# A change to a kernel

A Trainium2 kernel in Tile for eight cores. Each change is traced through the code before it is run; then its result is given, and at the end why.

## The inputs

From the reference program:

~~~python
kernel_name = 'mk_early_fusion_d1_tok_img1024_r4_e53ca8'
~~~

The reference program's inputs, by name, type and shape, before any split over the cores:

~~~text
x: bfloat16 [16, 3, 96, 96]
txt: bfloat16 [16, 32, 256]
L0_tok_cls_token: bfloat16 [1, 1, 256]
L0_tok_cls_pos_embedding: bfloat16 [1, 1, 256]
L0_tok_ln1_g: bfloat16 [768]
L0_tok_ln1_b: bfloat16 [768]
L0_tok_W: bfloat16 [768, 256]
L0_tok_bias: bfloat16 [256]
L0_tok_ln2_g: bfloat16 [256]
L0_tok_ln2_b: bfloat16 [256]
L0_attn_wq: bfloat16 [256, 256]
L0_attn_wk: bfloat16 [256, 256]
L0_attn_wv: bfloat16 [256, 256]
L0_attn_wo: bfloat16 [256, 256]
L0_ffn_gate_w: bfloat16 [8, 256]
L0_ffn_beta: bfloat16 [8]
L0_ffn_gate_proj_w: bfloat16 [8, 256, 512]
L0_ffn_up_proj_w: bfloat16 [8, 256, 512]
L0_ffn_down_proj_w: bfloat16 [8, 512, 256]
L0_ffn_shared_gate_w: bfloat16 [1, 256, 512]
L0_ffn_shared_up_w: bfloat16 [1, 256, 512]
L0_ffn_shared_down_w: bfloat16 [1, 512, 256]
~~~

## The kernel

This version passes the check below.

~~~python
import numpy as np
import concourse.bass as bass
import concourse.tile as tile
from concourse import mybir
from concourse.kernels.custom_comms.operand import DstId, remote_transfer
from concourse.libnrt import PhysicalAddress, get_dma_mask_from_physical, logical_to_physical_core_id
ACT = mybir.ActivationFunctionType
ALU = mybir.AluOpType
AX = mybir.AxisListType
BF = mybir.dt.bfloat16
F32 = mybir.dt.float32
FH = mybir.dt.float16
T = 69
NP = 36
EPS = 1e-5
def input_shard_spec():
    eight = ("core_a", "core_b", "hbm")
    return {"x": (eight, None, None, None), "txt": (eight, None, None)}
def _tables():
    bf = mybir.dt.np(BF)
    def pack(items, rows):
        cols, parts, pos = {}, [], 0
        for name, arr in items:
            full = np.zeros((rows, arr.shape[1]), np.float32)
            full[: arr.shape[0]] = arr
            cols[name] = (pos, arr.shape[1])
            parts.append(full)
            pos += arr.shape[1]
        return np.concatenate(parts, 1), cols
    eye = np.eye(128, dtype=np.float32)
    rot = np.zeros((128, 128), np.float32)
    for i in range(0, 128, 2):
        rot[i + 1, i] = -1.0
        rot[i, i + 1] = 1.0
    m8 = np.zeros((128, 8), np.float32)
    for h in range(8):
        m8[16 * h : 16 * h + 16, h] = 1
    rep = np.zeros((16, 2, 3, 112), np.float32)
    for s_ in range(2):
        for c in range(3):
            for p in range(16):
                rep[p, s_, c, 64 * s_ + 16 * c + p] = 1
    ca, cola = pack([("M8", m8), ("IR", np.concatenate([eye, rot], 1))], 128)
    selh = np.zeros((2, 77, T), np.float32)
    for b in range(2):
        selh[b, 68, 0:NP] = 1
        selh[b, 64, NP] = selh[b, 65, NP] = 1
        for i in range(32):
            selh[b, 32 * b + i, 37 + i] = 1
    selg = np.zeros((77, 100), np.float32)
    selg[67] = 1
    selb = np.zeros((77, 100), np.float32)
    selb[66] = 1
    selt = np.zeros((77, 8), np.float32)
    for i in range(8):
        selt[69 + i, i] = 1
    seqpos = np.concatenate([np.arange(1, 37), [0], np.arange(37, 69)])
    mq = np.where(seqpos[None, :] > seqpos[:, None], -1e30, 0.0).astype(np.float32)
    mk = np.ascontiguousarray(mq.T)
    omega = 1.0 / 10000.0 ** (np.arange(64, dtype=np.float64) / 63)
    y, x = np.meshgrid(np.arange(6), np.arange(6), indexing="ij")
    y = y.reshape(-1)[:, None] * omega[None]
    x = x.reshape(-1)[:, None] * omega[None]
    pe = np.concatenate([np.sin(x), np.cos(x), np.sin(y), np.cos(y)], 1).astype(np.float32)
    pet = np.zeros((T, 256), np.float32)
    pet[:NP] = pe
    cb, colb = pack(
        [("SELH0", selh[0]), ("SELH1", selh[1]), ("SELG", selg), ("SELB", selb), ("SELT", selt), ("MQ", mq), ("MK", mk)], 77)
    freqs = 1.0 / 10000.0 ** (np.arange(0, 16, 2, dtype=np.float64) / 16)
    ang = seqpos[:, None] * freqs[None, :]
    cos = np.repeat(np.cos(ang), 2, axis=1).T
    sin = np.repeat(np.sin(ang), 2, axis=1).T
    cs = np.stack([np.tile(cos, (8, 1)), np.tile(sin, (8, 1))], 1)
    cs = np.concatenate([cs.reshape(128, -1), eye[:, :T]], 1)
    return rep.reshape(16, -1).astype(bf), ca.astype(bf), cola, cb.astype(bf), colb, cs.astype(np.float32), pet
def _to_rank0(arm, buf, src, sem):
    rank = arm.logical % 8
    node = arm.node_id_4 & 1
    first = (arm.logical - rank) % 128
    here = logical_to_physical_core_id(first + rank, node, trn_type="TRN2")
    there = logical_to_physical_core_id(first, node, trn_type="TRN2")
    pa = PhysicalAddress.from_phys(there)
    return remote_transfer(
        dst_ids=[DstId(rid=pa.rid, pnc=pa.pnc)],
        dma_engine_mask=get_dma_mask_from_physical(here, there),
        remote_sem=sem,
        src=src,
        dst=buf[:, rank],
    )
def _arrivals(arm):
    node = arm.node_id_4 & 1
    phys = [logical_to_physical_core_id(i, node, trn_type="TRN2") for i in range(8)]
    return sum(get_dma_mask_from_physical(p, phys[0]).bit_count() for p in phys[1:])
def kernel(tc, ins, outs):
    nc = tc.nc
    rep, ca, cola, cb_, colb, cs, pet = _tables()
    rdram = nc.inline_tensor(rep, name="ktab_r")
    adram = nc.inline_tensor(ca, name="ktab_a")
    bdram = nc.inline_tensor(cb_, name="ktab_b")
    fdram = nc.inline_tensor(cs, name="ktab_f")
    pdram = nc.inline_tensor(pet, name="ktab_p")
    mm = nc.tensor.matmul
    V_, A_, G_ = nc.vector, nc.scalar, nc.gpsimd
    def bc(ap, shape):
        return ap.broadcast_to(shape)
    with tc.sbuf_pool(name="sb", bufs=1) as sb:
        def S(shape, name, dt=BF):
            return sb.tile(shape, dt, name=name)
        X = S([112, 2, 36, 16], "X")
        Wt = S([112, 8, 256], "Wt")
        gb1 = S([16, 2, 48], "gb1")
        R = S([16, 2, 3, 112], "R")
        A = S([128, ca.shape[1]], "A")
        B = S([77, cb_.shape[1]], "B")
        CSt = S([128, 3, T], "CSt", F32)
        tt = S([77, 256], "tt")
        betab = S([T, 8], "betab")
        dum = S([128, 512], "dum")
        ones = S([128, 1], "ones")
        V_.memset(X[32:64], 0.0)
        V_.memset(dum[:], 0.0)
        V_.memset(ones[:], 1.0)
        V_.memset(Wt[32:64], 0.0)
        pe0 = S([T, 256], "pe0", F32)
        def load_x(eng, b, c):
            eng.dma_start(
                out=X[16 * c : 16 * c + 16, b].rearrange("p (g w) j -> p g (w j)", w=6),
                in_=ins["x"][b, c].rearrange("(h p) w -> p h w", p=16),
            )
        Wsrc = ins["L0_tok_W"][:, :].rearrange("(p s q c) d -> s c p q d", p=16, s=2, q=8, c=3)
        def load_w(eng, s, c):
            eng.dma_start(out=Wt[64 * s + 16 * c : 64 * s + 16 * c + 16], in_=Wsrc[s, c])
        nc.gpsimd.dma_start(out=gb1[:, 0], in_=ins["L0_tok_ln1_g"][:].rearrange("(p f) -> p f", p=16))
        nc.gpsimd.dma_start(out=gb1[:, 1], in_=ins["L0_tok_ln1_b"][:].rearrange("(p f) -> p f", p=16))
        nc.gpsimd.dma_start(out=R[:].rearrange("p s c d -> p (s c d)"), in_=rdram[:, :])
        load_x(nc.gpsimd, 0, 2)
        load_x(nc.gpsimd, 1, 2)
        load_x(nc.sync, 0, 0)
        load_x(nc.scalar, 0, 1)
        load_x(nc.sync, 1, 0)
        load_x(nc.scalar, 1, 1)
        load_w(nc.sync, 0, 0)
        load_w(nc.scalar, 0, 1)
        load_w(nc.sync, 1, 0)
        load_w(nc.scalar, 1, 1)
        load_w(nc.sync, 0, 2)
        load_w(nc.scalar, 1, 2)
        nc.scalar.dma_start(out=B[:], in_=bdram[:, :])
        nc.scalar.preload_act_table_set("natural_log_exp_and_others")
        nc.gpsimd.dma_start(out=A[:], in_=adram[:, :])
        nc.gpsimd.dma_start(out=tt[66:67], in_=ins["L0_tok_bias"][:].unsqueeze(0))
        nc.gpsimd.dma_start(out=tt[67:68], in_=ins["L0_tok_ln2_g"][:].unsqueeze(0))
        nc.gpsimd.dma_start(out=tt[68:69], in_=ins["L0_tok_ln2_b"][:].unsqueeze(0))
        nc.gpsimd.dma_start(out=tt[65:66], in_=ins["L0_tok_cls_pos_embedding"][0])
        nc.gpsimd.dma_start(out=tt[64:65], in_=ins["L0_tok_cls_token"][0])
        nc.sync.dma_start(out=tt[0:64], in_=ins["txt"][:, :, :].rearrange("b t d -> (b t) d"))
        nc.sync.dma_start(out=pe0[:], in_=pdram[:, :])
        wraw = {}
        for n in "kqvo":
            wraw[n] = S([128, 2, 256], "wraw_" + n)
            nc.sync.dma_start(out=wraw[n][:], in_=ins["L0_attn_w" + n][:, :].rearrange("(o p) i -> p o i", p=128))
        nc.gpsimd.dma_start(out=CSt[:].rearrange("p a t -> p (a t)"), in_=fdram[:, :])
        nc.gpsimd.dma_start(out=tt[69:77], in_=ins["L0_ffn_gate_w"][:, :])
        nc.gpsimd.dma_start(out=betab[:], in_=ins["L0_ffn_beta"][:].partition_broadcast(T))
        wg, wu, wd = [], [], []
        for e in range(9):
            if e == 0:
                gsrc, usrc, dsrc = (ins["L0_ffn_shared_%s_w" % n][0] for n in ("gate", "up", "down"))
            else:
                gsrc, usrc, dsrc = (ins["L0_ffn_%s_proj_w" % n][e - 1] for n in ("gate", "up", "down"))
            g = S([128, 2, 512], "wg%d" % e)
            u = S([128, 2, 512], "wu%d" % e)
            d = S([128, 4, 256], "wd%d" % e)
            nc.sync.dma_start(out=g[:], in_=gsrc.rearrange("(k p) m -> p k m", p=128))
            nc.sync.dma_start(out=u[:], in_=usrc.rearrange("(k p) m -> p k m", p=128))
            nc.sync.dma_start(out=d[:], in_=dsrc.rearrange("(m p) h -> p m h", p=128))
            wg.append(g)
            wu.append(u)
            wd.append(d)
        def ka(name, rows=128):
            p, n = cola[name]
            return A[0:rows, p : p + n]
        def kb(name, rows=77):
            p, n = colb[name]
            return B[0:rows, p : p + n]
        I128 = ka("IR")[:, 0:128]
        IR = ka("IR")
        I69 = ka("IR", T)[:, 0:T]
        I69F = CSt[0:T, 2]
        epsc = S([128, 1], "epsc", F32)
        V_.memset(epsc[:], EPS)
        mhalf = S([T, 1], "mhalf", F32)
        V_.memset(mhalf[:], -0.5)
        onef = S([1, 1], "onef", F32)
        V_.memset(onef[:], 1.0)
        V = [S([T, 16, 17], "V%d" % b, FH) for b in range(2)]
        every = [S([T, 8, 256], "every%d" % b) for b in range(2)]
        GX = S([112, 2, 36, 8], "GX")
        GL = S([112, 2, 36, 8], "GL")
        X2 = S([112, 2, 36, 8], "X2")
        I128F = S([128, 128], "I128F", F32)
        t2T = S([128, 2, 128], "t2T", F32)
        varT = S([128, 128], "varT", F32)
        V_.memset(t2T[:], 0.0)
        V_.memset(varT[:], 1.0)
        M8 = S([128, 8, T], "M8", FH)
        for b in range(2):
            G_.memset(V[b][:], 1.0)
            G_.memset(every[b][:], 0.0)
        with tc.psum_pool(name="pa", bufs=1) as ps:
            def P1(shape, name):
                return ps.tile(shape, F32, name=name, tag="one", bufs=7)
            man = tc.manual_schedule(engines={mybir.EngineType.PE, mybir.EngineType.DVE, mybir.EngineType.Activation})
            man.__enter__()
            def rstd_of(out, var, eps, power=-0.5):
                A_.activation(out, var, ACT.Ln, bias=eps)
                A_.activation(out, out, ACT.Exp, scale=power)
            def dummy(n):
                for i in range(n):
                    mm(dps[:, 0:256], lhsT=dum[:, 0:128], rhs=dum[:, 0:256], start=True, stop=True)
            dps = ps.tile([128, 512], F32, name="dps", tag="acc", bufs=1)
            dummy(16)
            gbp = P1([112, 2, 8], "gbp")
            gbv = gb1[:].rearrange("p i (s q c) -> p i s q c", s=2, c=3)
            for s_ in range(2):
                for c in range(3):
                    mm(gbp[:], lhsT=R[:, s_, c], rhs=gbv[:, :, s_, :, c], start=(s_ + c == 0), stop=(s_ + c == 3))
            gbb = S([112, 2, 8], "gbb")
            gbf = S([112, 8], "gbf", F32)
            V_.tensor_copy(gbb[:], gbp[:])
            V_.tensor_copy(gbf[:], gbp[:, 0])
            for b in range(2):
                V_.tensor_copy(X[64:112, b, :, 0:8], X[0:48, b, :, 8:16])
            V_.tensor_tensor(GX[:], X[:, :, :, 0:8], bc(gbb[:, 0:1].unsqueeze(1), [112, 2, 36, 8]), op=ALU.mult)
            for k in range(8):
                V_.scalar_tensor_tensor(
                    GL[:, :, :, k], X[:, :, :, k], gbf[:, k : k + 1], GX[:, :, :, k], op0=ALU.mult, op1=ALU.subtract
                )
            A_.activation(X2[:], X[:, :, :, 0:8], ACT.Square)
            G_.tensor_copy(I128F[:], I128)
            gct = P1([128, 2, 2], "gct")
            dummy(3)
            for c in range(2):
                for k in range(8):
                    mm(gct[:, c], lhsT=Wt[:, k, 128 * c : 128 * c + 128], rhs=gbb[:, :, k],
                       start=(c == 0 and k == 0), stop=False, skip_group_check=True)
            sB = P1([128, 2, 2, 36], "sB")
            for i, src in ((0, X), (1, X2)):
                for k in range(8):
                    mm(sB[:, i], lhsT=bc(ones[0:112], [112, 128]), rhs=src[:, :, :, k], start=(k == 0), stop=(k == 7))
            zt = P1([128, 2, 2, 36], "zt")
            for c in range(2):
                for k in range(8):
                    mm(zt[:, c], lhsT=Wt[:, k, 128 * c : 128 * c + 128], rhs=GX[:, :, :, k],
                       start=(c == 0 and k == 0), stop=False, skip_group_check=True)
            for c in range(2):
                mm(gct[:, c, 1:2], lhsT=tt[64:69, 128 * c : 128 * c + 128], rhs=kb("SELB")[64:69, 0:1],
                   start=False, stop=(c == 1), skip_group_check=True)
            for c in range(2):
                for k in range(8):
                    mm(zt[:, c], lhsT=Wt[:, k, 128 * c : 128 * c + 128], rhs=GL[:, :, :, k],
                       start=False, stop=(c == 1 and k == 7), skip_group_check=True)
            g2 = P1([100, 256], "g2")
            mm(g2[:], lhsT=kb("SELG")[64:69], rhs=tt[64:69], start=True, stop=True)
            hpt = P1([T, 2, 256], "hpt")
            hp = hpt[:]
            for b in range(2):
                mm(hp[:, b], lhsT=kb("SELH%d" % b)[0:69], rhs=tt[0:69], start=True, stop=True, skip_group_check=True)
            gcs = S([128, 2, 2], "gcs", F32)
            negmu = S([128, 72], "negmu", F32)
            musq = S([128, 72], "musq", F32)
            std1 = S([128, 72], "std1", F32)
            v0 = S([128, 2, 72], "v0", F32)
            epst = S([100, 1], "epst", F32)
            def flat(ap):
                return ap.rearrange("p b t -> p (b t)")
            def toks(t):
                return t[:].rearrange("p (b t) -> p b t", b=2)[:, :, 0:36]
            vT = toks(varT)
            V_.tensor_scalar(negmu[:], flat(sB[:, 0]), -1.0 / 768, None, op0=ALU.mult)
            A_.activation(musq[:], flat(sB[:, 0]), ACT.Square, scale=1.0 / 768)
            V_.scalar_tensor_tensor(
                vT, sB[:, 1], 1.0 / 768, musq[:].rearrange("p (b t) -> p b t", b=2), op0=ALU.mult, op1=ALU.subtract
            )
            A_.activation(std1[:].rearrange("p (b t) -> p b t", b=2), vT, ACT.Ln, bias=epsc[:])
            A_.activation(std1[:], std1[:], ACT.Exp, scale=0.5)
            V_.tensor_copy(gcs[:], gct[:])
            for c in range(2):
                V_.tensor_scalar(v0[:, c], negmu[:], gcs[:, c, 0:1], None, op0=ALU.mult)
            for c in range(2):
                V_.scalar_tensor_tensor(v0[:, c], std1[:], gcs[:, c, 1:2], v0[:, c], op0=ALU.mult, op1=ALU.add)
            for c in range(2):
                V_.tensor_tensor(
                    t2T[:, c].rearrange("p (b t) -> p b t", b=2)[:, :, 0:36],
                    v0[:, c].rearrange("p (b t) -> p b t", b=2), zt[:, c], op=ALU.add,
                )
            wqk = S([128, 2, 2, 2, 2, 128], "wqk")
            wv = S([128, 2, 256], "wv")
            wo = S([128, 2, 256], "wo")
            gT = S([128, 2, 8], "gT")
            def prep_qk(i, ic, copy):
                p = P1([128, 2, 2, 128], "wp")
                for o in range(2):
                    mm(p[:, o], lhsT=wraw["qk"[i]][:, o, 128 * ic : 128 * ic + 128], rhs=IR, start=True, stop=True)
                copy(wqk[:, ic, i], p[:].rearrange("p o r d -> p r o d"))
            def prep_vo(n, dst, copy):
                p = P1([128, 2, 256], "wp")
                for ic in range(2):
                    for o in range(2):
                        mm(
                            p[:, ic, 128 * o : 128 * o + 128],
                            lhsT=wraw[n][:, o, 128 * ic : 128 * ic + 128],
                            rhs=I128,
                            start=True,
                            stop=True,
                        )
                copy(dst[:], p[:])
            def acopy(out, in_):
                A_.activation(out, in_, ACT.Copy)
            h = [S([T, 256], "h%d" % b, F32) for b in range(2)]
            bst = S([100, 6], "bst", F32)
            mv2 = S([100, 2], "mv2", F32)
            rs2 = S([100, 1], "rs2", F32)
            t3 = S([100, 256], "t3", F32)
            g2s = S([100, 256], "g2s", F32)
            A_.activation(g2s[:], g2[:], ACT.Copy)
            prep_qk(1, 0, acopy)
            dummy(2)
            t2p = P1([100, 257], "t2p")
            mm(t2p[:, 256:257], lhsT=varT[:, 0:100], rhs=I128F[:, 0:1], start=True, stop=True)
            for c in range(2):
                mm(t2p[:, 128 * c : 128 * c + 128], lhsT=t2T[:, c, 0:100], rhs=I128F[:], start=True, stop=True)
            for b in range(2):
                V_.tensor_tensor(h[b][:], hp[:, b], pe0[:], op=ALU.add)
            V_.tensor_scalar(epst[:], t2p[:, 256:257], EPS, EPS, op0=ALU.add, op1=ALU.mult)
            V_.bn_stats(bst[:], t2p[:, 0:256])
            V_.bn_aggr(mv2[:], bst[:])
            rstd_of(rs2[:], mv2[:, 1:2], epst[:])
            V_.scalar_tensor_tensor(t3[:], t2p[:, 0:256], mv2[:, 0:1], g2s[:], op0=ALU.subtract, op1=ALU.mult)
            prep_qk(1, 1, acopy)
            G_.tensor_copy(M8[:], bc(ka("M8").unsqueeze(2), [128, 8, T]))
            def LN2(b):
                lo = 64 * b
                V_.scalar_tensor_tensor(
                    h[b][0:36], t3[lo : lo + 36], rs2[lo : lo + 36], h[b][0:36], op0=ALU.mult, op1=ALU.add
                )
            norms, live = {}, {}
            def LNS(src, name, b):
                LNT(src, name, b)
                LNR(name, b)
            def LNT(src, name, b):
                st = S([T, 6], "%sst_%d" % (name, b), F32)
                mv = S([T, 2], "%smv_%d" % (name, b), F32)
                rs = S([T, 1], "%srs_%d" % (name, b), F32)
                norms[name, b] = mv, rs
                V_.bn_stats(st[:], src[:])
                V_.bn_aggr(mv[:], st[:])
            def LNR(name, b, pool=False):
                mv, rs = norms[name, b]
                if pool:
                    V_.tensor_scalar(mv[:, 1:2], mv[:, 1:2], EPS, None, op0=ALU.add)
                    G_.tensor_tensor(rs[:], mv[:, 1:2], mhalf[:], op=ALU.pow)
                else:
                    rstd_of(rs[:], mv[:, 1:2], epsc[0:T])
            def LNA(dst, src, name, b):
                mv, rs = norms[name, b]
                V_.tensor_scalar(dst[:], src[:], mv[:, 0:1], rs[:], op0=ALU.subtract, op1=ALU.mult)
            def FLIP(key, src, n):
                p = live[key] = P1([128, n, T], "flip")
                for k in range(n):
                    mm(p[:, k], lhsT=src[:, 128 * k : 128 * k + 128], rhs=I69F, start=True, stop=True)
            def vcopy(out, in_):
                V_.tensor_copy(out, in_)
            def SPLIT(dst, key, copy=None):
                p = live[key]
                (copy or acopy)(dst[:, 0], p[:])
                V_.tensor_tensor(dst[:, 1], p[:], dst[:, 0], op=ALU.subtract)
            two = range(2)
            xnw = [S([128, 2, 2, T], "xn%d" % b, FH) for b in two]
            xn = [t[:, 0] for t in xnw]
            cbr = [S([128, 8, 70], "cbr%d" % b, FH) for b in two]
            xc = [S([128, 8, 2, 70], "xc%d" % b, FH) for b in two]
            h1 = [S([T, 256], "h1_%d" % b, F32) for b in two]
            xa = [S([T, 256], "xa_%d" % b, F32) for b in two]
            xf = [S([T, 256], "xf_%d" % b, F32) for b in two]
            xaT = [S([128, 2, 2, T], "xaT%d" % b, FH) for b in two]
            rc = [S([128, 2, 4, T], "rc_%d" % b, F32) for b in two]
            qkT = [S([128, 2, 2, T], "qkT%d" % b, FH) for b in two]
            kx = [S([128, 2, 8, T], "kx%d" % b, FH) for b in two]
            negmax = [S([T, 4, 4], "negmax_%d" % b) for b in two]
            PT = [S([T, 4, 4, T], "PT_%d" % b, FH) for b in two]
            On = [S([T, 2, 128], "On_%d" % b, F32) for b in two]
            OT = [S([128, 2, 2, T], "OT_%d" % b, FH) for b in two]
            rec = [S([T, 2, 8], "rec_%d" % b, F32) for b in two]
            def QK(b):
                for r in range(2):
                    qk = live["qk", b, r] = P1([128, 4, T], "qk")
                    for i in (1, 0):
                        for o in range(2):
                            for k in range(2):
                                mm(
                                    qk[:, i * 2 + o],
                                    lhsT=wqk[:, k, i, r, o, :],
                                    rhs=xaT[b][:, 0, k],
                                    start=(k == 0),
                                    stop=(k == 1),
                                )
            def VV(b):
                vp = P1([T, 256], "vp")
                for w in range(2):
                    for k in range(2):
                        mm(vp[:], lhsT=xaT[b][:, w, k], rhs=wv[:, k, :], start=(k + w == 0), stop=(k + w == 2))
                A_.activation(V[b][:, :, 0:16], vp[:].rearrange("t (h d) -> t h d", h=16), ACT.Copy)
            def RC(b, r):
                V_.tensor_tensor(rc[b][:, r], live["qk", b, r][:], bc(CSt[:, r : r + 1], [128, 4, T]), op=ALU.mult)
            def RA(b):
                V_.tensor_tensor(qkT[b][:].rearrange("p i o t -> p (i o) t"), rc[b][:, 0], rc[b][:, 1], op=ALU.add)
            def KX(b, o):
                V_.tensor_tensor(kx[b][:, o], bc(qkT[b][:, 1, o : o + 1], [128, 8, T]), M8[:], op=ALU.mult)
            def SC(b, u):
                sc = live["sc", b, u] = P1([T, 4, T], "sc")
                o, j = u // 2, u % 2
                mm(sc[:], lhsT=I69, rhs=bc(kb("MQ", T).unsqueeze(1), [T, 4, T]), start=True, stop=False)
                mm(sc[:], lhsT=qkT[b][:, 0, o, :], rhs=kx[b][:, o, 4 * j : 4 * j + 4, :], start=False, stop=True)
            def MX(b, u):
                V_.tensor_reduce(negmax[b][:, u], live["sc", b, u][:], axis=AX.X, op=ALU.max, negate=True)
            def ST(b, u):
                sT = live["sT", b, u] = P1([T, 4, T], "sT")
                o, j = u // 2, u % 2
                mm(sT[:], lhsT=I69, rhs=bc(kb("MK", T).unsqueeze(1), [T, 4, T]), start=True, stop=False, skip_group_check=True)
                for hd in range(4):
                    mm(sT[:, hd], lhsT=kx[b][:, o, 4 * j + hd, :], rhs=qkT[b][:, 0, o, :], start=False, stop=False, skip_group_check=True)
                for hd in range(4):
                    mm(sT[:, hd], lhsT=bc(negmax[b][:, u, hd : hd + 1], [T, T]), rhs=I69, start=False, stop=(hd == 3), skip_group_check=True)
            def EX(b, u):
                A_.activation(PT[b][:, u], live["sT", b, u][:], ACT.Exp, scale=0.25)
            def AV(b, u):
                if u % 2 == 0:
                    live["av", b, u // 2] = P1([T, 8, 17], "av")
                av = live["av", b, u // 2]
                for hd in range(4):
                    mm(av[:, 4 * (u % 2) + hd, :], lhsT=PT[b][:, u, hd, :], rhs=V[b][:, 4 * u + hd, :], start=True, stop=True)
            def NM(b, o):
                av = live["av", b, o]
                V_.reciprocal(rec[b][:, o], av[:, :, 16])
                V_.tensor_tensor(
                    On[b][:, o].rearrange("t (h d) -> t h d", h=8),
                    av[:, :, 0:16],
                    bc(rec[b][:, o].unsqueeze(2), [T, 8, 16]),
                    op=ALU.mult,
                )
            def FO(b, o):
                FLIP(("ot", b, o), On[b][:, o], 1)
            def FS(b, o, copy=None):
                SPLIT(OT[b][:, :, o : o + 1], ("ot", b, o), copy)
            def WO(b):
                wp = live["wo", b] = P1([T, 256], "wop")
                for k in range(2):
                    for w in range(2):
                        mm(wp[:], lhsT=OT[b][:, w, k], rhs=wo[:, k], start=(k + w == 0), stop=(k + w == 2))
            def RES(b):
                V_.tensor_tensor(h1[b][:], live["wo", b][:], h[b][:], op=ALU.add)
            bl = [S([T, 8], "bl_%d" % b, F32) for b in two]
            top = [S([T, 8], "top_%d" % b, F32) for b in two]
            sg = [S([T, 8], "sg_%d" % b, F32) for b in two]
            ce = [S([T, 8], "ce_%d" % b) for b in two]
            def GATE(b):
                lg = live["lg", b] = P1([T, 8], "lg")
                for i in range(2):
                    for k in range(2):
                        mm(lg[:], lhsT=xnw[b][:, i, k], rhs=gT[:, k, :], start=(k + i == 0), stop=(k + i == 2))
            def PICK(b):
                lg = live["lg", b]
                V_.tensor_tensor(bl[b][:], lg[:], betab[:], op=ALU.add)
                A_.activation(sg[b][:], lg[:], ACT.Tanh, scale=0.5)
                V_.max(top[b][:], bl[b][:])
                V_.tensor_scalar(sg[b][:], sg[b][:], 0.5, 0.5, op0=ALU.mult, op1=ALU.add)
                V_.scalar_tensor_tensor(ce[b][:], bl[b][:], top[b][:, 1:2], sg[b][:], op0=ALU.is_ge, op1=ALU.mult)
            def SPREAD(b):
                for g in range(2):
                    cbp = P1([128, 4, T], "cbp")
                    for e in range(4):
                        mm(cbp[:, e], lhsT=bc(ce[b][:, 4 * g + e : 4 * g + e + 1], [T, 128]), rhs=I69, start=True, stop=True)
                    acopy(cbr[b][:, 4 * g : 4 * g + 4, 0:T], cbp[:])
            def XC(b):
                for g in range(2):
                    V_.tensor_tensor(
                        xc[b][:, 4 * g : 4 * g + 4, :, 0:T],
                        bc(xn[b][:, :, 0:T].unsqueeze(1), [128, 4, 2, T]),
                        bc(cbr[b][:, 4 * g : 4 * g + 4, 0:T].unsqueeze(2), [128, 4, 2, T]),
                        op=ALU.mult,
                    )
            def UG(e, b):
                G = P1([128, 4 * T], "G")[:]
                for m in range(4):
                    for k in range(2):
                        mm(G[:, m * T : m * T + T], lhsT=wg[e][:, k, 128 * m : 128 * m + 128], rhs=xn[b][:, k, 0:T], start=(k == 0), stop=(k == 1))
                sl = live["sl", e, b] = sb.tile([128, 4 * T], BF, name="sl", tag="sl", bufs=6)
                A_.activation(sl[:], G, ACT.Silu)
            def UU(e, b):
                U = P1([128, 4 * T], "U")[:]
                for m in range(4):
                    for k in range(2):
                        rhs = xn[b][:, k, 0:T] if e == 0 else xc[b][:, e - 1, k, 0:T]
                        mm(U[:, m * T : m * T + T], lhsT=wu[e][:, k, 128 * m : 128 * m + 128], rhs=rhs, start=(k == 0), stop=(k == 1))
                hh = live["hh", e, b] = sb.tile([128, 4, T], BF, name="hh", tag="hh", bufs=4)
                V_.tensor_tensor(hh[:].rearrange("p m t -> p (m t)"), live["sl", e, b][:], U, op=ALU.mult)
            def UP(e, b):
                UG(e, b)
                UU(e, b)
            def DOWN(e, b):
                hh = live["hh", e, b]
                for m in range(2):
                    for k in range(4):
                        mm(
                            acc[:, b, m], lhsT=wd[e][:, k, 128 * m : 128 * m + 128], rhs=hh[:, k],
                            start=(e == 0 and b == 0 and k == 0 and m == 0), stop=(e == 8 and k == 3 and m == 1),
                            skip_group_check=True,
                        )
            dummy(8)
            LN2(0)
            LNS(h[0], "a", 0)
            LN2(1)
            prep_qk(0, 0, acopy)
            LNA(xa[0], h[0], "a", 0)
            dummy(6)
            FLIP("xa0", xa[0], 2)
            LNS(h[1], "a", 1)
            SPLIT(xaT[0], "xa0")
            prep_qk(0, 1, acopy)
            LNA(xa[1], h[1], "a", 1)
            QK(0)
            FLIP("xa1", xa[1], 2)
            SPLIT(xaT[1], "xa1")
            RC(0, 0)
            RC(0, 1)
            prep_vo("v", wv, acopy)
            RA(0)
            QK(1)
            KX(0, 0)
            VV(0)
            RC(1, 0)
            SC(0, 0)
            MX(0, 0)
            SC(0, 1)
            KX(0, 1)
            VV(1)
            MX(0, 1)
            RC(1, 1)
            prep_vo("o", wo, acopy)
            ttp = P1([128, 2, 8], "ttp")
            for k in range(2):
                mm(ttp[:, k, :], lhsT=tt[:, 128 * k : 128 * k + 128], rhs=kb("SELT"), start=True, stop=True)
            A_.activation(gT[:], ttp[:], ACT.Copy)
            seq = [(b, u) for b in two for u in range(4)]
            NS = len(seq)
            def pe_step(t):
                if t + 2 < NS:
                    SC(*seq[t + 2])
                if t < NS:
                    ST(*seq[t])
                if 0 <= t - 2 < NS:
                    AV(*seq[t - 2])
            def dve_mx(t):
                if t + 2 < NS:
                    MX(*seq[t + 2])
            def act_ex(t):
                if t < NS:
                    EX(*seq[t])
            pe_step(0); act_ex(0); dve_mx(0); RA(1); KX(1, 0)
            pe_step(1); act_ex(1); dve_mx(1)
            pe_step(2); act_ex(2); dve_mx(2); KX(1, 1)
            pe_step(3); act_ex(3); dve_mx(3); NM(0, 0)
            pe_step(4); FO(0, 0); act_ex(4); FS(0, 0); dve_mx(4)
            pe_step(5); act_ex(5); dve_mx(5); NM(0, 1)
            pe_step(6); FO(0, 1); act_ex(6); FS(0, 1)
            pe_step(7); WO(0); act_ex(7); NM(1, 0); RES(0); LNT(h1[0], "f", 0)
            pe_step(8); FO(1, 0); FS(1, 0)
            LNR("f", 0)
            nc.scalar.preload_act_table_set("silu_and_others")
            dummy(2)
            pe_step(9); NM(1, 1); LNA(xf[0], h1[0], "f", 0)
            dummy(5)
            FO(1, 1); FS(1, 1, vcopy)
            dummy(3)
            FLIP("xf0", xf[0], 2)
            WO(1)
            SPLIT(xnw[0], "xf0", vcopy)
            RES(1)
            dummy(3)
            GATE(0)
            LNT(h1[1], "f", 1)
            LNR("f", 1, pool=True)
            PICK(0)
            co_ = tc.collective(replica_groups=[list(range(8))], shared_outs=[e[:] for e in every], sems=2)
            co = co_.__enter__()
            acc = ps.tile([128, 2, 2, T], F32, name="acc", tag="acc", bufs=1)
            UP(0, 0)
            UG(1, 0)
            LNA(xf[1], h1[1], "f", 1)
            SPREAD(0)
            UG(2, 0)
            FLIP("xf1", xf[1], 2)
            XC(0)
            DOWN(0, 0)
            SPLIT(xnw[1], "xf1")
            UU(1, 0)
            GATE(1)
            UU(2, 0)
            PICK(1)
            DOWN(1, 0)
            UG(0, 1)
            UU(0, 1)
            SPREAD(1)
            DOWN(2, 0)
            UP(3, 0)
            XC(1)
            DOWN(0, 1)
            order = [(4, 0), (1, 1), (5, 0), (2, 1), (6, 0), (3, 1), (7, 0), (4, 1), (8, 0), (5, 1), (6, 1), (7, 1), (8, 1)]
            prev = (3, 0)
            for unit in order:
                UP(*unit)
                DOWN(*prev)
                prev = unit
            DOWN(*prev)
            out = outs[0][:, :, :].rearrange("(r b) t d -> b t r d", b=2)
            man.__exit__(None, None, None)
            for b in range(2):
                h2 = S([128, 2, T], "h2_%d" % b, FH)
                A_.activation(h2[:], acc[:, b], ACT.Copy)
                fo = P1([T, 256], "fo")
                for m in range(2):
                    mm(fo[:, 128 * m : 128 * m + 128], lhsT=h2[:, m], rhs=I128, start=True, stop=True)
                V_.tensor_tensor(every[b][:, 0], fo[:], h1[b][:], op=ALU.add)
                for arm in tc.SwitchCoreId([mybir.EngineType.Pool], n=512):
                    if arm.logical % 8:
                        co.remote_dma_fused([_to_rank0(arm, every[b], every[b][:, 0], co.sems[b].sem)])
                    else:
                        co.wait_entry_barrier(synchronizes=[every[b][:]])
                        co.wait_inc(co.sems[b], _arrivals(arm), acquire=[every[b][:]])
                dst = out[b]
                for lo, hi, at, eng in ((0, 36, 1, nc.sync), (36, 37, 0, nc.scalar), (37, 69, 37, nc.gpsimd)):
                    eng.dma_start(out=dst[at : at + hi - lo], in_=every[b][lo:hi])
            co_.__exit__(None, None, None)
~~~

## The check

Each version is built for the chip and then run in the instruction-level simulator with its race detector on. The run must end, and the outputs must be finite and agree with the reference within bounds. A version can fail by a data race, a semaphore race, a deadlock, NaN or inf, wrong values, a read of memory that it has not written, or a refusal by the build. The simulator fills memory that was never written with NaN and refuses most reads of bytes that still belong to an earlier tile. Tile gives a tile its slot at its first write; tiles of one tag take their slots in the order in which the code first writes them, while other ready work may be reordered; a deadlock over slots is found when the kernel is built.

## Change 1, to the kernel above

~~~diff
--- before.py
+++ after.py
@@ -219,7 +219,7 @@
                 for i in range(n):
                     mm(dps[:, 0:256], lhsT=dum[:, 0:128], rhs=dum[:, 0:256], start=True, stop=True)
             dps = ps.tile([128, 512], F32, name="dps", tag="acc", bufs=1)
-            dummy(16)
+            dummy(13)
             gbp = P1([112, 2, 8], "gbp")
             gbv = gb1[:].rearrange("p i (s q c) -> p i s q c", s=2, c=3)
             for s_ in range(2):
@@ -227,17 +227,17 @@
                     mm(gbp[:], lhsT=R[:, s_, c], rhs=gbv[:, :, s_, :, c], start=(s_ + c == 0), stop=(s_ + c == 3))
             gbb = S([112, 2, 8], "gbb")
             gbf = S([112, 8], "gbf", F32)
+            for b in range(2):
+                V_.tensor_copy(X[64:112, b, :, 0:8], X[0:48, b, :, 8:16])
             V_.tensor_copy(gbb[:], gbp[:])
             V_.tensor_copy(gbf[:], gbp[:, 0])
-            for b in range(2):
-                V_.tensor_copy(X[64:112, b, :, 0:8], X[0:48, b, :, 8:16])
             V_.tensor_tensor(GX[:], X[:, :, :, 0:8], bc(gbb[:, 0:1].unsqueeze(1), [112, 2, 36, 8]), op=ALU.mult)
-            for k in range(8):
+            for k in range(6):
                 V_.scalar_tensor_tensor(
                     GL[:, :, :, k], X[:, :, :, k], gbf[:, k : k + 1], GX[:, :, :, k], op0=ALU.mult, op1=ALU.subtract
                 )
             A_.activation(X2[:], X[:, :, :, 0:8], ACT.Square)
-            G_.tensor_copy(I128F[:], I128)
+            A_.activation(I128F[:], I128, ACT.Copy)
             gct = P1([128, 2, 2], "gct")
             dummy(3)
             for c in range(2):
@@ -256,16 +256,16 @@
             for c in range(2):
                 mm(gct[:, c, 1:2], lhsT=tt[64:69, 128 * c : 128 * c + 128], rhs=kb("SELB")[64:69, 0:1],
                    start=False, stop=(c == 1), skip_group_check=True)
-            for c in range(2):
-                for k in range(8):
-                    mm(zt[:, c], lhsT=Wt[:, k, 128 * c : 128 * c + 128], rhs=GL[:, :, :, k],
-                       start=False, stop=(c == 1 and k == 7), skip_group_check=True)
             g2 = P1([100, 256], "g2")
             mm(g2[:], lhsT=kb("SELG")[64:69], rhs=tt[64:69], start=True, stop=True)
             hpt = P1([T, 2, 256], "hpt")
             hp = hpt[:]
             for b in range(2):
                 mm(hp[:, b], lhsT=kb("SELH%d" % b)[0:69], rhs=tt[0:69], start=True, stop=True, skip_group_check=True)
+            for k in range(8):
+                for c in range(2):
+                    mm(zt[:, c], lhsT=Wt[:, k, 128 * c : 128 * c + 128], rhs=GL[:, :, :, k],
+                       start=False, stop=(c == 1 and k == 7), skip_group_check=True)
             gcs = S([128, 2, 2], "gcs", F32)
             negmu = S([128, 72], "negmu", F32)
             musq = S([128, 72], "musq", F32)
@@ -278,6 +278,10 @@
                 return t[:].rearrange("p (b t) -> p b t", b=2)[:, :, 0:36]
             vT = toks(varT)
             V_.tensor_scalar(negmu[:], flat(sB[:, 0]), -1.0 / 768, None, op0=ALU.mult)
+            for k in range(6, 8):
+                V_.scalar_tensor_tensor(
+                    GL[:, :, :, k], X[:, :, :, k], gbf[:, k : k + 1], GX[:, :, :, k], op0=ALU.mult, op1=ALU.subtract
+                )
             A_.activation(musq[:], flat(sB[:, 0]), ACT.Square, scale=1.0 / 768)
             V_.scalar_tensor_tensor(
                 vT, sB[:, 1], 1.0 / 768, musq[:].rearrange("p (b t) -> p b t", b=2), op0=ALU.mult, op1=ALU.subtract
@@ -289,11 +293,10 @@
                 V_.tensor_scalar(v0[:, c], negmu[:], gcs[:, c, 0:1], None, op0=ALU.mult)
             for c in range(2):
                 V_.scalar_tensor_tensor(v0[:, c], std1[:], gcs[:, c, 1:2], v0[:, c], op0=ALU.mult, op1=ALU.add)
-            for c in range(2):
-                V_.tensor_tensor(
-                    t2T[:, c].rearrange("p (b t) -> p b t", b=2)[:, :, 0:36],
-                    v0[:, c].rearrange("p (b t) -> p b t", b=2), zt[:, c], op=ALU.add,
-                )
+            V_.tensor_tensor(
+                t2T[:].rearrange("p c (b t) -> p c b t", b=2)[:, :, :, 0:36],
+                v0[:].rearrange("p c (b t) -> p c b t", b=2), zt[:], op=ALU.add,
+            )
             wqk = S([128, 2, 2, 2, 2, 128], "wqk")
             wv = S([128, 2, 256], "wv")
             wo = S([128, 2, 256], "wo")
~~~

### Trace

1. The hunks, in order.
   - `dummy(16)` becomes `dummy(13)`: matmuls into `dps`, tag `acc`.
   - The two copies `X[64:112, b, :, 0:8] <- X[0:48, b, :, 8:16]` move above the copies of `gbp` into `gbb` and `gbf`.
   - The first loop that writes `GL[:, :, :, k]` goes from `range(8)` to `range(6)`.
   - The `I128F` copy goes from `G_` to `A_`.
   - The `zt` matmuls with `rhs=GL[:, :, :, k]` move below `g2` and `hp`, with k outermost and c inside.
   - A second `GL` loop, `range(6, 8)`, appears after the `negmu` instruction.
   - The two `t2T` adds become one over both c.

2. `dummy(13)`. Each dummy writes `dps[:, 0:256]` with `start=True, stop=True`, from `dum`, which `V_.memset(dum[:], 0.0)` fills. Nothing reads `dps`. Its tag has `bufs=1`, and the other tile of that tag, `acc`, is first written much later by `DOWN(0, 0)`. Three fewer matmuls leave the order of first writes in the tag alone. This place closes.

3. The moved copies into `X`. Could a reader of `X[64:112]` now come first? The first readers are `GX`, the `GL` loop, `X2` and the `sB` matmuls, and all still stand after both copies. The source rows 0 to 47 come from `load_x` with c = 0, 1, 2, at rows 0, 16 and 32, and the memset of rows 32 to 63 precedes the load of rows 32 to 47. The copies do not touch `gbp`. `GX` reads `gbb[:, 0:1]` and the `GL` loop reads `gbf`, both written above them. This place closes on program order alone.

4. `A_.activation(I128F[:], I128, ACT.Copy)`. The source is `A[0:128, ...][:, 0:128]` in bf16, in SBUF, written by the DMA from `adram`. The destination is fp32 in SBUF, [128, 128]. Both operands are ones ScalarE can reach: the Trainium skill's SBUF page says that all engines read SBUF and all but TensorE write it. `I128F` is first read by the `t2p` matmuls, after this line. Is a cycle on the Activation queue possible? The instruction needs only that DMA, and the DMA waits on nothing computed. This place closes.

5. The merged `t2T` add. `t2T[:].rearrange("p c (b t) -> p c b t", b=2)[:, :, :, 0:36]` has shape [128, 2, 2, 36]. `v0` is [128, 2, 72], viewed as [128, 2, 2, 36], and `zt` is [128, 2, 2, 36]. The shapes agree. One tensor input is in PSUM (`zt`) and one in SBUF (`v0`), so the limit of one PSUM input holds. The columns 36 to 63 of each half keep the zeros of `V_.memset(t2T[:], 0.0)`. Both `v0` slices are finished by the two loops above. This place closes.

6. The pool tag `one`, with 7 slots. First writes go `gbp`, `gct`, `sB`, `zt`, `g2`, `hpt`, then `wp`. In the passing code `zt` is already first written by the `GX` matmuls, before `g2`, and that is still so. Seven tiles fill seven slots, and the following `t2p` takes the slot of `gbp`, whose readers `gbb` and `gbf` stand far above. No new slot wait arises.

7. The `zt` flags. The only `start` is at `c == 0 and k == 0` of the `GX` group. `zt` takes 2 * 2 * 36 * 4 = 576 bytes, inside one bank. `g2` and `hpt` have their own banks, so their `start=True` does not clear the bits of `zt`. With k outside, the last matmul is k = 7, c = 1, and it carries `stop=True`. Reordering the additions does not change what is summed. The flags close.

8. The data of the `GL` matmuls. Question: is every `GL[:, :, :, k]` written before it is read? The kernel allocates `GL = S([112, 2, 36, 8], "GL")`; no memset names it and no DMA does. Its only writers are the two `scalar_tensor_tensor` loops. By program text:
   - `for k in range(6)` writes k = 0, 1, 2, 3, 4, 5.
   - Then come `X2`, `I128F`, `gct`, `sB`, the `GX` part of `zt`, `g2` and `hp`.
   - `for k in range(8): for c in range(2): mm(zt[:, c], ..., rhs=GL[:, :, :, k], ...)` reads k = 0 to 7.
   - Then `gcs`, `negmu` and the other allocations, and `V_.tensor_scalar(negmu[:], ...)`.
   - Only then `for k in range(6, 8)` writes k = 6 and 7.

9. The trips by hand. At k = 0, the two matmuls read column 0, written by the first loop. At k = 5, they read column 5, the last column of that loop. At k = 6, c = 0, the matmul reads `GL[:, :, :, 6]`, on 112 partitions with 72 values each. No earlier instruction in the text has written those bytes. The same holds for k = 6, c = 1 and both matmuls at k = 7.

10. Could the later writes still serve these reads? Dependencies are derived from the accesses in the order in which the code issues them. A read followed by a write of the same bytes is a write-after-read, so the DVE instructions for k = 6 and 7 wait for the PE matmuls, not the other way round. PE, DVE and Activation are also under `tc.manual_schedule`. The DVE queue then makes no cycle: PE waits only for columns 0 to 5, and DVE at k = 6 waits for PE. So there is no deadlock and no unordered pair, and the late values are simply never used by `zt`.

11. Could another tile's data lie there? Pool `sb` has `bufs=1`, and `GL` is a name of its own, so its slot holds only `GL`. Columns 6 and 7 hold the simulator's NaN fill. The interleaving, with a stride of 8 elements between k columns, leaves exactly those two of each eight elements untouched. The build's slot rule is satisfied, since the tile has its first write at k = 0, so nothing before the run is shown to stop it.

12. What follows from the read. If the run went on past the read, `zt` would accumulate the NaN, the merged add would carry it into `t2T`, then `t2p`, `t3` and `h`, and so to the outputs. The NaN would be a consequence; the first event is the PE matmul at k = 6 taking bytes that were never written.

13. Ranking. Step 9 is certain on every schedule, since step 10 orders the write after the read. Steps 2 to 7 close. The forecast is a failure by reading never-written memory at the first `GL` matmul with k = 6; a report of NaN further on is the nearest alternative name for the same fault.

Verdict before the run: it reads memory that it has not written, or goes out of bounds (chance of passing: 2 in 100).

### Result

The version read memory that it had not written, or went out of bounds.

~~~text
concourse.bass_interp.WorkerFailure: Worker process crashed during simulation: 1 (exit code 1), 2 (exit code 1), 3 (exit code 1), 4 (exit code 1), 5 (exit code 1), 6 (exit code 1), 7 (exit code 1), 8 (exit code 1)
Worker 1 raised RuntimeError: Attempt to read data for sbuf tensor GL_214 (id: 57) accessed memory that's uninitialized
(The other workers' errors are in this exception's `raised`, and on stderr.)
~~~

## Trying a fix

Step 9 already finds this fault: the message's `GL_214` is the tile `GL`, and the uninitialized bytes are its columns k = 6 and 7, read by the `zt` matmuls before `for k in range(6, 8)` writes them. A repair must issue those writes first; moving the matmuls below that loop keeps the split the change wanted.

~~~diff
--- before.py
+++ after.py
@@ -263,8 +263,4 @@
             for b in range(2):
                 mm(hp[:, b], lhsT=kb("SELH%d" % b)[0:69], rhs=tt[0:69], start=True, stop=True, skip_group_check=True)
-            for k in range(8):
-                for c in range(2):
-                    mm(zt[:, c], lhsT=Wt[:, k, 128 * c : 128 * c + 128], rhs=GL[:, :, :, k],
-                       start=False, stop=(c == 1 and k == 7), skip_group_check=True)
             gcs = S([128, 2, 2], "gcs", F32)
             negmu = S([128, 72], "negmu", F32)
@@ -283,4 +279,8 @@
                     GL[:, :, :, k], X[:, :, :, k], gbf[:, k : k + 1], GX[:, :, :, k], op0=ALU.mult, op1=ALU.subtract
                 )
+            for k in range(8):
+                for c in range(2):
+                    mm(zt[:, c], lhsT=Wt[:, k, 128 * c : 128 * c + 128], rhs=GL[:, :, :, k],
+                       start=False, stop=(c == 1 and k == 7), skip_group_check=True)
             A_.activation(musq[:], flat(sB[:, 0]), ACT.Square, scale=1.0 / 768)
             V_.scalar_tensor_tensor(
~~~

All eight columns of `GL` are now written in program order before the first `GL` matmul, and the merged `t2T` add still reads `zt` after the last one. The PE order is unchanged, since no other matmul lies between the two places. DVE reaches k = 6 after `negmu`, which needs only `sB`, issued earlier on PE, so no cycle forms. Slots and flags stay as they were. A fault hidden in the other hunks remains the small risk. Chance of passing: 94 in 100.

The patched version passed the check.

The run confirms that the uninitialized read is gone with both `GL` loops issued above the matmuls; it does not test each other hunk alone, and the patched version was not run on a chip. The patch cures the fault. It gives up only the matmuls' place in the text: no other PE work lies between, so PE order is unchanged. Moving the `range(6, 8)` loop above the matmuls would supply the same order.

## Why change 1 failed

The deciding rule, from the code and the message: a read issued before the first write of its bytes is never fed by that write, because dependencies follow the order in which the code issues accesses. In the original kernel one `range(8)` loop filled `GL` before any matmul that reads it.

The result on a chip could not be relied on either (not run): the matmuls would take whatever bytes SBUF held and add them to `zt`, hence to `t2T` and the outputs.

The trace in hindsight. The forecast was right, and steps 8 and 9 decided it. The result bears out step 13's order of events, since the run stopped on the read and not on a NaN. The patched version passed with the issue order alone changed.

Step 11 is false in part: "with a stride of 8 elements between k columns". In `GL`, of shape [112, 2, 36, 8], k is the innermost index, so neighbouring k columns lie 1 element apart, and 8 elements is the step within one column. That two of each eight elements stay unwritten is still true.

To carry over. When a producing loop is split and its tail moved down, list for each index the line that writes it and check that it stands above every reader, above all when the consuming loop is moved in the same change.
